# Order of the vector engine's work inside each trip of the key phase: row statistics against the low-half evictions

A Trainium2 kernel in raw Bass, reviewed for correctness before it was run.

## The reference

~~~python
import numpy as np
import jax
import jax.numpy as jnp
def _softmax(x, axis=-1):
    return jax.nn.softmax(x, axis=axis)
def _gelu(x):
    return jax.nn.gelu(x, approximate=True)
def _silu(x):
    return jax.nn.silu(x)
def _sigmoid(x):
    return jax.nn.sigmoid(x)
def _layernorm(x, axis=-1, eps=1e-05):
    m = jnp.mean(x, axis=axis, keepdims=True)
    v = jnp.var(x, axis=axis, keepdims=True)
    return (x - m) / jnp.sqrt(v + eps)
def _scatter_add(tgt, idx, src, axis=0):
    return tgt.at[idx].add(src)
def _segment_sum(src, seg, n):
    return jax.ops.segment_sum(src, seg, n)
kernel_name = 'mk_seq_preln_d1_jaxref_r4_ebba24'
def setup_inputs(seed: int=0):
    np.random.seed(seed)
    _w = jnp.asarray
    def _L0_attn_setup():
        import jax, jax.numpy as jnp
        import numpy as np
        EPS = 1e-05
        def layernorm(x, g, b):
            m = jnp.mean(x, axis=-1, keepdims=True)
            v = jnp.mean(jnp.square(x - m), axis=-1, keepdims=True)
            return (x - m) * jax.lax.rsqrt(v + EPS) * g + b
        def delta(x, gates_w, gates_b, lr_w, lr_b, out_w, out_b):
            N, T, C = x.shape
            qkv = x @ gates_w + gates_b
            q, k, v = jnp.split(qkv, 3, axis=-1)
            lr = x @ lr_w + lr_b
            k = k / jnp.linalg.norm(k, axis=-1, keepdims=True)
            K = jnp.tril(jnp.einsum('ntc,nsc->nts', k, k), k=-1)
            A = K + jnp.eye(T, dtype=x.dtype)
            u = jax.scipy.linalg.solve_triangular(A, v, lower=True)
            score = jnp.einsum('nsk,ntk->nst', q, k)
            y = jnp.einsum('nst,ntv->nsv', score, lr * u)
            return y @ out_w + out_b
        def mlp(x, w1, b1, w2, b2):
            return jax.nn.relu(x @ w1 + b1) @ w2 + b2
        N, T, C = (8, 512, 256)
        key = jax.random.key(seed)
        ks = jax.random.split(key, 16)
        s = 0.02
        return {'x': jax.random.normal(ks[0], (N, T, C), jnp.float32), 'dn_g': jnp.ones((C,), jnp.float32), 'dn_b': jnp.zeros((C,), jnp.float32), 'gates_w': jax.random.normal(ks[1], (C, 3 * C), jnp.float32) * s, 'gates_b': jnp.zeros((3 * C,), jnp.float32), 'lr_w': jax.random.normal(ks[2], (C, 1), jnp.float32) * s, 'lr_b': jnp.zeros((1,), jnp.float32), 'out_w': jax.random.normal(ks[3], (C, C), jnp.float32) * s, 'out_b': jnp.zeros((C,), jnp.float32), 'mn_g': jnp.ones((C,), jnp.float32), 'mn_b': jnp.zeros((C,), jnp.float32), 'w1': jax.random.normal(ks[4], (C, C), jnp.float32) * s, 'b1': jnp.zeros((C,), jnp.float32), 'w2': jax.random.normal(ks[5], (C, C), jnp.float32) * s, 'b2': jnp.zeros((C,), jnp.float32)}
    _L0_attn_in = _L0_attn_setup()
    def _L0_ffn_setup():
        import jax, jax.numpy as jnp
        import numpy as np
        DIM = 256
        HIDDEN = 768
        SCALE = 1.0 / 127.0
        def _dequant(w_int, dtype):
            return w_int.astype(dtype) * jnp.asarray(SCALE, dtype)
        key = jax.random.key(seed)
        k_x, k_g, k_u, k_d = jax.random.split(key, 4)
        x = jax.random.normal(k_x, (4, 512, DIM), dtype=jnp.float32)
        w_gate = jax.random.randint(k_g, (HIDDEN, DIM), -127, 128, dtype=jnp.int32)
        w_up = jax.random.randint(k_u, (HIDDEN, DIM), -127, 128, dtype=jnp.int32)
        w_down = jax.random.randint(k_d, (DIM, HIDDEN), -127, 128, dtype=jnp.int32)
        return {'x': x, 'w_gate': w_gate, 'w_up': w_up, 'w_down': w_down}
    _L0_ffn_in = _L0_ffn_setup()
    _d = {'L0_attn_x': _L0_attn_in['x'], 'L0_attn_dn_g': _L0_attn_in['dn_g'], 'L0_attn_dn_b': _L0_attn_in['dn_b'], 'L0_attn_gates_w': _L0_attn_in['gates_w'], 'L0_attn_gates_b': _L0_attn_in['gates_b'], 'L0_attn_lr_w': _L0_attn_in['lr_w'], 'L0_attn_lr_b': _L0_attn_in['lr_b'], 'L0_attn_out_w': _L0_attn_in['out_w'], 'L0_attn_out_b': _L0_attn_in['out_b'], 'L0_attn_mn_g': _L0_attn_in['mn_g'], 'L0_attn_mn_b': _L0_attn_in['mn_b'], 'L0_attn_w1': _L0_attn_in['w1'], 'L0_attn_b1': _L0_attn_in['b1'], 'L0_attn_w2': _L0_attn_in['w2'], 'L0_attn_b2': _L0_attn_in['b2'], 'L0_ffn_w_gate': _L0_ffn_in['w_gate'], 'L0_ffn_w_up': _L0_ffn_in['w_up'], 'L0_ffn_w_down': _L0_ffn_in['w_down']}
    _x0 = _d['L0_attn_x']
    _d['L0_attn_x'] = jax.random.normal(jax.random.fold_in(jax.random.key(seed), 1), (32, 512, 256), dtype=_x0.dtype)
    del _x0
    return _d
def reference(L0_attn_x, L0_attn_dn_g, L0_attn_dn_b, L0_attn_gates_w, L0_attn_gates_b, L0_attn_lr_w, L0_attn_lr_b, L0_attn_out_w, L0_attn_out_b, L0_attn_mn_g, L0_attn_mn_b, L0_attn_w1, L0_attn_b1, L0_attn_w2, L0_attn_b2, L0_ffn_w_gate, L0_ffn_w_up, L0_ffn_w_down):
    def _L0_attn_ref(x, dn_g, dn_b, gates_w, gates_b, lr_w, lr_b, out_w, out_b, mn_g, mn_b, w1, b1, w2, b2):
        import jax, jax.numpy as jnp
        import numpy as np
        EPS = 1e-05
        def layernorm(x, g, b):
            m = jnp.mean(x, axis=-1, keepdims=True)
            v = jnp.mean(jnp.square(x - m), axis=-1, keepdims=True)
            return (x - m) * jax.lax.rsqrt(v + EPS) * g + b
        def delta(x, gates_w, gates_b, lr_w, lr_b, out_w, out_b):
            N, T, C = x.shape
            qkv = x @ gates_w + gates_b
            q, k, v = jnp.split(qkv, 3, axis=-1)
            lr = x @ lr_w + lr_b
            k = k / jnp.linalg.norm(k, axis=-1, keepdims=True)
            K = jnp.tril(jnp.einsum('ntc,nsc->nts', k, k), k=-1)
            A = K + jnp.eye(T, dtype=x.dtype)
            u = jax.scipy.linalg.solve_triangular(A, v, lower=True)
            score = jnp.einsum('nsk,ntk->nst', q, k)
            y = jnp.einsum('nst,ntv->nsv', score, lr * u)
            return y @ out_w + out_b
        def mlp(x, w1, b1, w2, b2):
            return jax.nn.relu(x @ w1 + b1) @ w2 + b2
        x = x + delta(layernorm(x, dn_g, dn_b), gates_w, gates_b, lr_w, lr_b, out_w, out_b)
        x = x + mlp(layernorm(x, mn_g, mn_b), w1, b1, w2, b2)
        return x
    def _L0_ffn_ref(x, w_gate, w_up, w_down):
        import jax, jax.numpy as jnp
        import numpy as np
        DIM = 256
        HIDDEN = 768
        SCALE = 1.0 / 127.0
        def _dequant(w_int, dtype):
            return w_int.astype(dtype) * jnp.asarray(SCALE, dtype)
        wg = _dequant(w_gate, x.dtype)
        wu = _dequant(w_up, x.dtype)
        wd = _dequant(w_down, x.dtype)
        gate = jnp.einsum('bsd,hd->bsh', x, wg)
        up = jnp.einsum('bsd,hd->bsh', x, wu)
        h = jax.nn.silu(gate) * up
        return jnp.einsum('bsh,dh->bsd', h, wd)
    x = L0_attn_x
    x = x + _L0_attn_ref(_layernorm(x, axis=-1), L0_attn_dn_g, L0_attn_dn_b, L0_attn_gates_w, L0_attn_gates_b, L0_attn_lr_w, L0_attn_lr_b, L0_attn_out_w, L0_attn_out_b, L0_attn_mn_g, L0_attn_mn_b, L0_attn_w1, L0_attn_b1, L0_attn_w2, L0_attn_b2)
    x = x + _L0_ffn_ref(_layernorm(x, axis=-1), L0_ffn_w_gate, L0_ffn_w_up, L0_ffn_w_down)
    return x
_drawn_inputs = setup_inputs
def setup_inputs(seed=0):
    import zlib
    import numpy as np
    out = dict(_drawn_inputs(seed))
    spreads = {'L0_attn_dn_g': (1.0, 0.2),
     'L0_attn_dn_b': (0.0, 0.309),
     'L0_attn_gates_b': (0.0, 0.1),
     'L0_attn_out_b': (0.0, 0.1),
     'L0_attn_mn_g': (1.0, 0.6),
     'L0_attn_mn_b': (0.0, 0.8),
     'L0_attn_b1': (0.0, 0.556),
     'L0_attn_b2': (0.0, 0.1)}
    factors = {}
    for name, (base, spread) in spreads.items():
        noise = np.random.default_rng([zlib.crc32(name.encode()), seed]).standard_normal(out[name].shape)
        drawn = base * np.exp(spread * noise) if base else spread * noise
        out[name] = jnp.asarray(drawn.astype(out[name].dtype))
    for name, factor in factors.items():
        out[name] = (out[name] * factor).astype(out[name].dtype)
    return out
~~~

## The kernel before

This version passed the check below.

Parts that the change does not touch are left out, as marked.

~~~python
from contextlib import ExitStack
import concourse.bass as bass
from concourse import mybir
ALU = mybir.AluOpType
ACT = mybir.ActivationFunctionType
F32 = mybir.dt.float32
F32R = mybir.dt.float32r
I32 = mybir.dt.int32
P = 128
EPS = 1e-5
QUANT = 1.0 / 127.0
SUB = 32
A0, A1, A2, S0, FG, FU, FO0, FO1 = range(8)
def wait(eng, sem, value):
    if isinstance(value, int) and value <= 0:
        return
    eng.wait_ge(sem, value)
def delta_block_kernel(nc, x, dn_g, dn_b, gates_w, gates_b, lr_w, lr_b, out_w, out_b, mn_g, mn_b,
                       w1, b1, w2, b2, w_gate, w_up, w_down, out):
    NS, T, C = x.shape
    H = w_gate.shape[0]
    TB, CB, HB = T // P, C // P, H // P
    LOWER = TB * (TB - 1) // 2
    OFF = LOWER * P
    GCOL = {(1, 0): 0, (2, 0): P, (2, 1): 2 * P, (3, 0): 3 * P, (3, 1): 4 * P, (3, 2): 5 * P}
    GW = OFF + TB * P
    S_S, S_B, S_R1, S_SH, S_LR = range(5)
    NSUB = T // SUB
    GROUP = P // NSUB
    SLOTS = NS // GROUP
    QPB = P // SUB
    assert TB == 4 and CB == 2 and NS % GROUP == 0 and NS >= 3
    xhT_d = nc.dram_tensor("xhT_scratch", [NS, P, 2 * CB * T], F32, kind="Internal").ap()
    gg_d = nc.dram_tensor("gg_scratch", [NS, P, GW], F32, kind="Internal").ap()
    low_d = nc.dram_tensor("low_scratch", [NS * NSUB, SUB * SUB], F32, kind="Internal").ap()
    inv_d = nc.dram_tensor("inv_scratch", [NS * NSUB, SUB * SUB], F32, kind="Internal").ap()
    invT_d = nc.dram_tensor("invT_scratch", [NS * NSUB, SUB * SUB], F32, kind="Internal").ap()
# ... lines 38 to 45 left out
    INV_STEPS = 2 + 2 * (SUB - 1)
    with ExitStack() as ctx:
        def sb(name, shape, dt=F32, c=ctx):
            return c.enter_context(nc.sbuf_tensor(name, shape, dt))
        held = []
        def sem(name):
            held.append(nc.alloc_semaphore(name=name))
# ... lines 53 to 59 left out
        ps = ctx.enter_context(nc.psum_tensor("ps", [P, 8, 512], F32))
# ... lines 61 to 92 left out
        gg_out = [ctx.enter_context(nc.semaphore(f"gg_out{q}")) for q in range(2)]
        low_out = [ctx.enter_context(nc.semaphore(f"low_out{q}")) for q in range(2)]
# ... lines 95 to 100 left out
        ready = ctx.enter_context(nc.semaphore("ready"))
# ... lines 102 to 171 left out
        with ExitStack() as pre:
            KW = C + 2
            wall = sb("wallk", [P, CB, KW], c=pre)
            brow = sb("browk", [1, KW], c=pre)
            diff = sb("diff", [P, CB], c=pre)
            diff_bc = sb("diff_bc", [P, CB, P], c=pre)
            shift = sb("shiftk", [P, KW], c=pre)
            wfold = sb("wfoldk", [P, CB, KW], c=pre)
            wkT = sb("wkT", [P, CB, C], c=pre)
            s2 = pair("s", [P, CB, C], c=pre)
            pT = [sb(f"pT{q}", [P, 2, CB, 2 + T], F32R, c=pre) for q in range(2)]
            pT2 = [(t[:, 0, :, :], t[:, 1, :, :]) for t in pT]
            pads, loaded = sem("pads"), sem("loaded")
            ones_set, zeroed, minus = sem("ones_set"), sem("zeroed"), sem("minus")
            diff_done, diff_bc_done = sem("diff_done"), sem("diff_bc_done")
            shift_ps, shift_done, fold_done = sem("shift_ps"), sem("shift_done"), sem("fold_done")
            wkT_ps, wkT_ev, s_ps, s_hi, s_lo = sem("wkT_ps"), sem("wkT_ev"), sem("s_ps"), sem("s_hi"), sem("s_lo")
            lr_hi, lr_lo = sem("lr_hi"), sem("lr_lo")
            id_done, x32_zero = sem("id_done"), sem("x32_zero")
            T0, P0, G0 = 0, 2, 4
            def setup_sp(sp):
                load_x(sp, 0)
                with nc.allow_non_contiguous_dma(reason="a few columns, once"):
                    sp.dma_start(wall[:, :, 0:C], gates_v[:, :, C:2 * C]).then_inc(loaded, 16)
                    sp.dma_start(dcol[:, 0, :], col(dn_g)).then_inc(loaded, 16)
                    sp.dma_start(dcol[:, 1, :], col(dn_b)).then_inc(loaded, 16)
                    sp.dma_start(brow[:, 0:C], row(gates_b)[:, C:2 * C]).then_inc(loaded, 16)
                    sp.wait_ge(pads, 2)
                    sp.dma_start(wall[:, :, C:C + 1], lr_w.rearrange("(k p) o -> p k o", p=P)).then_inc(loaded, 16)
                    sp.dma_start(brow[:, C:C + 1], row(lr_b)).then_inc(loaded, 16)
            def setup_pool(pool):
                pool.memset(wall[:, :, C:KW], 0.0).then_inc(pads, 1)
                pool.memset(brow[:, C:KW], 0.0).then_inc(pads, 1)
                pool.memset(ones[:, :], 1.0).then_inc(ones_set, 1)
                pool.wait_ge(ones_set, 1)
                pool.affine_select(out=ident[:, :], in_=ones[:, :], compare_op=ALU.is_equal, fill=0.0,
                                   base=0, pattern=[[-1, P]], channel_multiplier=1).then_inc(id_done, 1)
                pool.memset(upper[:, :], 0.0).then_inc(zeroed, 1)
                pool.wait_ge(zeroed, 1)
                for a in range(QPB - 1):
                    pool.memset(upper[a * SUB:(a + 1) * SUB, (a + 1) * SUB:P], -1.0).then_inc(minus, 1)
                pool.wait_ge(minus, QPB - 1)
                pool.memset(eps4[:, :], EPS)
                pool.memset(mhalf4[:, :], -0.5)
                pool.memset(zero4[:, :], 0.0)
                pool.memset(one4[:, :], 1.0)
                pool.memset(x32[:, :, :], 0.0).then_inc(x32_zero, 1)
                pool.memset(xT32[:, :, :], 0.0).then_inc(x32_zero, 1)
                pool.wait_ge(x32_zero, 2)
                pool.wait_ge(id_done, 1)
            def setup_dve(dve):
                dve.wait_ge(ones_set, 1)
                dve.wait_ge(loaded, 6 * 16)
                dve.tensor_tensor(diff[:, :], dcol[:, 1, :], dcol[:, 0, :], ALU.subtract).then_inc(diff_done, 1)
                dve.wait_ge(diff_done, 1)
                for k in range(CB):
                    dve.tensor_scalar(diff_bc[:, k, :], ones[:, :], diff[:, k:k + 1], None,
                                      ALU.mult).then_inc(diff_bc_done, 1)
                dve.wait_ge(shift_done, 1)
                for k in range(CB):
                    dve.scalar_tensor_tensor(out=wfold[:, k, :], in0=wall[:, k, :], scalar=dcol[:, 0, k:k + 1],
                                             in1=shift[:, :], op0=ALU.mult, op1=ALU.add).then_inc(fold_done, 1)
            def setup_lr(dve):
                dve.wait_ge(fold_done, CB)
                for q in range(2):
                    dve.tensor_copy(pT2[q][0][:, :, 0:2], wfold[:, :, C:KW]).then_inc(lr_hi, 1)
                dve.wait_ge(lr_hi, 2)
                for q in range(2):
                    dve.tensor_tensor(pT2[q][1][:, :, 0:2], wfold[:, :, C:KW], pT2[q][0][:, :, 0:2].bitcast(F32),
                                      ALU.subtract).then_inc(lr_lo, 1)
            def s_bank():
                return ps[:, G0 + 1, :].rearrange("p (k c) -> p k c", c=C)
            def setup_s(dve):
                dve.wait_ge(s_hi, 1)
                dve.tensor_tensor(s2[1][:, :, :], s_bank(), s2[0][:, :, :].bitcast(F32), ALU.subtract).then_inc(s_lo, 1)
            def setup_act(act):
                act.wait_ge(shift_ps, 1)
                act.activation(shift[:, :], ps[:, P0, 0:KW], ACT.Copy, scale=1.0 / C).then_inc(shift_done, 1)
                act.wait_ge(wkT_ps, 1)
                act.activation(wkT[:, :, :], ps[:, G0, :].rearrange("p (k c) -> p k c", c=C), ACT.Copy).then_inc(wkT_ev, 1)
            def act_s(act):
                act.wait_ge(s_ps, 1)
                act.activation(s2[0][:, :, :], s_bank(), ACT.Copy).then_inc(s_hi, 1)
            def setup_pe(pe):
                pe.wait_ge(loaded, 6 * 16)
                pe.wait_ge(ones_set, 1)
                pe.wait_ge(diff_bc_done, CB)
                for k in range(CB):
                    pe.matmul(ps[:, P0, 0:KW], diff_bc[:, k, :], wall[:, k, :], start=(k == 0), stop=False)
                pe.matmul(ps[:, P0, 0:KW], ones[0:1, :], brow[:, :], start=False, stop=True).then_inc(shift_ps, 1)
                pe.wait_ge(id_done, 1)
                pe.wait_ge(fold_done, CB)
                for o in range(CB):
                    for k in range(CB):
                        mm = pe.transpose(ps[:, G0, o * C + k * P:o * C + (k + 1) * P], wfold[:, k, o * P:(o + 1) * P], ident[:, :])
                mm.then_inc(wkT_ps, 1)
                pe.wait_ge(wkT_ev, 1)
                for m in range(CB):
                    for o in range(CB):
                        mm = pe.matmul(ps[:, G0 + 1, m * C:(m + 1) * C], wkT[:, o, m * P:(m + 1) * P], wkT[:, o, :],
                                       start=(o == 0), stop=(o == CB - 1))
                mm.then_inc(s_ps, 1)
            xk = sb("xk", [P, 3, TB, C], c=pre)
            bst = sb("bst", [P, 2, TB, 6], c=pre)
            mv = sb("mv", [P, TB, 2], c=pre)
            lns = sb("lns", [P, 7, TB], c=pre)
            xhTk = [sb(f"xhTk{q}", [P, 2, CB, T], F32R, c=pre) for q in range(3)]
            xhTk2 = [(t[:, 0, :, :], t[:, 1, :, :]) for t in xhTk]
            x_in, xhT_out = sems("x_in", 3), sem("xhT_out")
            bn_done, bn_copied = sem("bn_done"), sem("bn_copied")
            mv_done, ln_done, xh_done = sem("mv_done"), sem("ln_done"), sem("xh_done")
            lstep, ln_half = sems("lstep", 8), sem("ln_half")
            xhT_ps, xhT_hi, xhT_lo = sems("xhT_ps", CB), sems("xhT_hi", CB), sems("xhT_lo", CB)
            pT_ps, pT_hi, pT_lo = sems("pT_ps", CB), sems("pT_hi", CB), sems("pT_lo", CB)
            g_ps, g_act, g_dve = sem("g_ps"), sem("g_act"), sem("g_dve")
            def load_x(sp, n):
                sp.dma_start(xk[:, n % 3, :, :], x_v[n]).then_inc(x_in[n % 3], 16)
            def store_xhT(sp, n):
                for k in range(CB):
                    sp.wait_ge(xhT_lo[k], n + 1)
                sp.dma_start(xhT_d[n], xhTk[n % 3][:, :, :, :].bitcast(F32).rearrange("p h k t -> p (h k t)")).then_inc(xhT_out, 16)
            def store_gram(sp, n):
                sp.wait_ge(g_act, n + 1)
                sp.wait_ge(g_dve, n + 1)
                for a in range(QPB):
                    sp.dma_start(low_v[n][a], ggk[n % 2][a * SUB:(a + 1) * SUB, OFF:GW].rearrange("p (j c) -> p j c", c=P)
                                 [:, :, a * SUB:(a + 1) * SUB]).then_inc(low_out[n % 2], 16)
                sp.dma_start(gg_d[n], ggk[n % 2]).then_inc(gg_out[n % 2], 16)
            def keys_sp(sp):
                for n in range(1, 3):
                    load_x(sp, n)
                sp.wait_ge(xh_done, 1)
                load_x(sp, 3)
                store_xhT(sp, 0)
                for n in range(NS):
                    if n >= 2:
                        store_gram(sp, n - 2)
                    if n + 4 < NS:
                        sp.wait_ge(xh_done, n + 2)
                        load_x(sp, n + 4)
                    if n + 1 < NS:
                        store_xhT(sp, n + 1)
                    if n < 4:
                        load_weights(sp, n)
                    if n == GROUP + 2:
                        load_low(sp)
                    if n == INV_LAST + 1:
                        store_inv(sp)
                    if n == INV_LAST + 2:
                        load_first(sp)
            def stats(dve, n):
                dve.wait_ge(x_in[n % 3], 16 * (n // 3 + 1))
                wait(dve, ln_done, n)
                for j in range(TB):
                    bn = dve.bn_stats(bst[:, 0, j, :], xk[:, n % 3, j, :])
                bn.then_inc(bn_done, 1)
                dve.wait_ge(bn_done, n + 1)
                dve.tensor_copy(bst[:, 1, :, :], bst[:, 0, :, :]).then_inc(bn_copied, 1)
                dve.wait_ge(bn_copied, n + 1)
                for j in range(TB):
                    agg = dve.bn_aggr(mv[:, j, :], bst[:, 1, j, :])
                agg.then_inc(mv_done, 1)
            def dve_xhT(dve, n):
                for k in range(CB):
                    dve.wait_ge(xhT_hi[k], n + 1)
                    dve.tensor_tensor(xhTk2[n % 3][1][:, k, :], ps[:, T0 + k, :], xhTk2[n % 3][0][:, k, :].bitcast(F32),
                                      ALU.subtract).then_inc(xhT_lo[k], 1)
            def dve_pT(dve, n):
                for k in range(CB):
                    dve.wait_ge(pT_hi[k], n + 1)
                    dve.tensor_tensor(pT2[n % 2][1][:, k, 2:2 + T], ps[:, P0 + k, :], pT2[n % 2][0][:, k, 2:2 + T].bitcast(F32),
                                      ALU.subtract).then_inc(pT_lo[k], 1)
            grams = ps[:, G0:G0 + TB, :]
            def blocks(n):
                return ggk[n % 2].rearrange("p (j c) -> p j c", c=P)
            def stored(eng, n):
                wait(eng, gg_out[n % 2], 16 * (n // 2))
                wait(eng, low_out[n % 2], 16 * QPB * (n // 2))
            def act_g(act, n):
                act.wait_ge(g_ps, n + 1)
                stored(act, n)
                act.activation(ggk[n % 2][:, P:P + 2 * C].rearrange("p (j c) -> p j c", c=C), grams[:, 2:4, 2:2 + C], ACT.Copy)
                act.activation(blocks(n)[:, LOWER + 2, :], grams[:, 2, 2 + C:2 + C + P], ACT.Copy)
                act.activation(scal[:, n, S_LR, 2:4].unsqueeze(2), grams[:, 2:4, 0:1], ACT.Copy).then_inc(g_act, 1)
            def dve_g(dve, n):
                dve.wait_ge(g_ps, n + 1)
                stored(dve, n)
                dve.tensor_copy(blocks(n)[:, 0:LOWER + 2:LOWER + 1, :], grams[:, 1, 2:2 + C].rearrange("p (j c) -> p j c", c=P))
                dve.tensor_copy(blocks(n)[:, LOWER - 1:LOWER + 4:4, :],
                                grams[:, 0, 2 + P:2 + P + C].rearrange("p (j c) -> p j c", c=P))
                dve.tensor_copy(blocks(n)[:, LOWER, :], grams[:, 0, 2:2 + P])
                dve.tensor_copy(scal[:, n, S_LR, 0:2].unsqueeze(2), grams[:, 0:2, 0:1]).then_inc(g_dve, 1)
            def keys_dve(dve):
                stats(dve, 0)
                setup_dve(dve)
                stats(dve, 1)
                setup_s(dve)
                dve_xhT(dve, 0)
                setup_lr(dve)
                stats(dve, 2)
                for n in range(NS):
                    if n >= 2:
                        dve_g(dve, n - 2)
                    if n + 3 < NS:
                        stats(dve, n + 3)
                    dve_pT(dve, n)
                    if n + 1 < NS:
                        dve_xhT(dve, n + 1)
                    prep_dve(dve, n - PREP)
                    if n == INV_FIRST - 1:
                        for q in range(2):
                            invert_step(dve, lanes0, 0, q)
                dve_g(dve, NS - 2)
                dve_g(dve, NS - 1)
            def act_xhT(act, n):
                wait(act, xhT_out, 16 * (n - 2))
                for k in range(CB):
                    act.wait_ge(xhT_ps[k], n + 1)
                    act.activation(xhTk2[n % 3][0][:, k, :], ps[:, T0 + k, :], ACT.Copy).then_inc(xhT_hi[k], 1)
            def act_pT(act, n):
                for k in range(CB):
                    act.wait_ge(pT_ps[k], n + 1)
                    act.activation(pT2[n % 2][0][:, k, 2:2 + T], ps[:, P0 + k, :], ACT.Copy).then_inc(pT_hi[k], 1)
            def make_xh(act, n):
                act.wait_ge(ln_done, n + 1)
                for k in range(CB):
                    wait(act, xhT_ps[k], n)
                for j in range(TB):
                    op = act.activation(xh[:, j, :], xk[:, n % 3, j, :], ACT.Identity,
                                        scale=scal[:, n, S_S, j:j + 1], bias=scal[:, n, S_B, j:j + 1])
                op.then_inc(xh_done, 1)
            def keys_act(act):
                make_xh(act, 0)
                act_s(act)
                act_xhT(act, 0)
                make_xh(act, 1)
                for n in range(NS):
                    if n >= 2:
                        act_g(act, n - 2)
                    act_pT(act, n)
                    if n + 1 < NS:
                        act_xhT(act, n + 1)
                    if n + 2 < NS:
                        make_xh(act, n + 2)
                    prep_act(act, n - PREP)
                act_g(act, NS - 2)
                act_g(act, NS - 1)
            def norms(pool, n):
                m, v = mv[:, :, 0], mv[:, :, 1]
                L = [lns[:, q, :] for q in range(7)]
                s_, b_, r1, sh = (scal[:, n, q, :] for q in (S_S, S_B, S_R1, S_SH))
                steps = [(L[0], v, eps4[:, :], ALU.add), (r1, L[0], mhalf4[:, :], ALU.pow),
                         (L[1], r1, r1, ALU.mult), (L[2], L[1], v, ALU.mult), (L[3], L[2], eps4[:, :], ALU.add),
                         (L[4], L[3], mhalf4[:, :], ALU.pow), (s_, L[4], r1, ALU.mult),
                         (L[5], s_, m, ALU.mult)]
                pool.wait_ge(mv_done, n + 1)
                for q, (o, a, b, op) in enumerate(steps):
                    pool.tensor_tensor(o, a, b, op).then_inc(lstep[q], 1)
                    pool.wait_ge(lstep[q], n + 1)
                pool.tensor_tensor(b_, one4[:, :], L[5], ALU.subtract)
                pool.tensor_tensor(L[6], m, r1, ALU.mult).then_inc(ln_half, 1)
                pool.wait_ge(ln_half, n + 1)
                pool.tensor_tensor(sh, zero4[:, :], L[6], ALU.subtract).then_inc(ln_done, 1)
            def keys_pool(pool):
                for n in range(3):
                    norms(pool, n)
                for n in range(NS):
                    if n + 3 < NS:
                        norms(pool, n + 3)
                    prep_pool(pool, n - PREP)
                    if n == INV_FIRST - 2:
                        invert_start(pool, lanes0, 0)
                    for q in range(2 + INV_EACH * (n - INV_FIRST), 2 + INV_EACH * (n - INV_FIRST + 1)):
                        if 2 <= q < INV_STEPS:
                            invert_step(pool, lanes0, 0, q)
                        elif q == INV_STEPS:
                            invert_flip(pool, lanes0, 0, flipped0)
                key_scales(pool, 0, first_in, 16 * FIRST, first_rho, 1)
            def pe_xhT(pe, n):
                pe.wait_ge(xh_done, n + 1)
                for k in range(CB):
                    wait(pe, xhT_lo[k], n)
                prep_evicted(pe, n - 2 - PREP)
                for k in range(CB):
                    for j in range(TB):
                        mm = pe.transpose(ps[:, T0 + k, j * P:(j + 1) * P], xh[:, j, k * P:(k + 1) * P], ident[:, :])
                    mm.then_inc(xhT_ps[k], 1)
            def pe_pT(pe, n):
                for m in range(CB):
                    wait(pe, pT_lo[m], n)
                    split_matmul(pe, ps[:, P0 + m, :], s2, [(slice(None), k, slice(m * P, (m + 1) * P)) for k in range(CB)],
                                 xhTk2[n % 3], [(slice(None), k, slice(None)) for k in range(CB)], True, True,
                                 before=None if m else lambda k: pe.wait_ge(xhT_lo[k], n + 1)).then_inc(pT_ps[m], 1)
            def pe_gram(pe, n):
                wait(pe, g_act, n)
                wait(pe, g_dve, n)
                def row(j, bank, at, c0, w, before=None):
                    return split_matmul(pe, ps[:, G0 + bank, at:at + w],
                                        xhTk2[n % 3], [(slice(None), k, slice(j * P, (j + 1) * P)) for k in range(CB)],
                                        pT2[n % 2], [(slice(None), k, slice(c0, c0 + w)) for k in range(CB)], True, True,
                                        before=before)
                row(3, 3, 0, 0, 2 + C, lambda k: pe.wait_ge(pT_lo[k], n + 1))
                row(2, 2, 0, 0, 2 + C + P)
                row(1, 1, 0, 0, 2 + C)
                row(0, 0, 0, 0, 2 + P)
                row(3, 0, 2 + P, 2 + C, C).then_inc(g_ps, 1)
            def keys_pe(pe):
                pe_xhT(pe, 0)
                pe.wait_ge(s_lo, 1)
                for n in range(NS):
                    pe_pT(pe, n)
                    if n + 1 < NS:
                        pe_xhT(pe, n + 1)
                    if n == 1:
                        pe.wait_ge(lr_lo, 2)
                    if n >= 1:
                        pe_gram(pe, n - 1)
                    prep_pe(pe, n - PREP)
                pe_gram(pe, NS - 1)
            lanes0 = (sb("low0", [P, SUB * SUB], c=pre), sb("inv0", [P, SUB * SUB], c=pre),
                      sb("tmp0", [P, SUB // 2 * SUB // 2], c=pre)) + lane_sems("_first")
            inv_out, first_in, first_rho = sem("inv_out_first"), sem("first_in"), sems("first_rho", 3)
            FIRST = 2 * QPB + 4
            INV_FIRST, INV_EACH = GROUP + 4, 4
            INV_LAST = INV_FIRST + (INV_STEPS - 2) // INV_EACH
            flipped0 = sem("flipped_first")
            assert INV_LAST + 2 < NS
            QV = 2 * C
            wqv = sb("wqv", [P, CB, QV], c=pre)
            bqv = sb("bqv", [1, QV], c=pre)
            mcol = sb("mcol", [P, 3, CB], c=pre)
            wo = sb("wo", [P, CB, C], c=pre)
            w1raw = sb("w1raw", [P, CB, C], c=pre)
            borow = sb("borow", [P, C], c=pre)
            wgi = sb("wgi", [P, HB, C], I32, c=pre)
            wui = sb("wui", [P, HB, C], I32, c=pre)
            wdi = sb("wdi", [P, CB, H], I32, c=pre)
            wgf, wuf, wdf = wgi[:, :, :].bitcast(F32), wui[:, :, :].bitcast(F32), wdi[:, :, :].bitcast(F32)
            shift_qv = sb("shift", [P, QV], c=pre)
            wscaled = sb("wscaled", [P, CB, QV], c=pre)
            wfold_qv = sb("wfold", [P, CB, QV], c=pre)
            wvT = sb("wvT", [P, CB, C], c=pre)
            wqT = sb("wqT", [P, CB, C], c=pre)
            wvo = sb("wvo", [P, CB, C], c=pre)
            wqk = sb("wqk", [P, CB, C], c=pre)
            w1f = sb("w1f", [P, CB, C], c=pre)
            w2f = sb("w2f", [P, CB, C], c=pre)
            b1w = sb("b1w", [P, CB], c=pre)
            w_loaded, ints_in, ints_f = sem("w_loaded"), sem("ints_in"), sem("ints_f")
            scaled = sem("scaled")
            w_shift_ps, w_shift_done, w_fold_done = sem("w_shift_ps"), sem("w_shift_done"), sem("w_fold_done")
            tq_ps, tq_done, vo_ps, vo_done = sem("tq_ps"), sem("tq_done"), sem("vo_ps"), sem("vo_done")
            qk_ps, qk_done = sem("qk_ps"), sem("qk_done")
            b1_ps, b1_sb, b1_done, w1_done, bo_done = sem("b1_ps"), sem("b1_sb"), sem("b1_done"), sem("w1_done"), sem("bo_done")
            w_split_hi, w_split_done, wt_ps, wt_ev = sem("w_split_hi"), sem("w_split_done"), sem("wt_ps"), sem("wt_ev")
            LOADS = 11
            whole = ((w2f, w22, None, 0), (w1f, w12, w1_done, CB), (wqk, wqk2, qk_done, 1), (wvo, wvo2, vo_done, 1))
            PREP = 6
            FFN_AT, FFN_STEPS = 6, 3 * HB * CB // 4
            def piece(q):
                return ps[:, T0 + 1, q * P:(q + 1) * P]
            pieces = ps[:, T0 + 1, :].rearrange("p (q c) -> p q c", c=P)
            def four(t):
                return t.rearrange("p (q c) -> p q c", c=P)
            def load_low(sp):
                lows_stored(sp, GROUP)
                sp.dma_start(lanes0[0][:, :], low_slot[0]).then_inc(lanes0[3], 16)
            def store_inv(sp):
                sp.wait_ge(flipped0, 1)
                sp.dma_start(inv_slot[0], lanes0[1][:, :]).then_inc(inv_out, 16)
                sp.dma_start(invT_slot[0], lanes0[0][:, :]).then_inc(inv_out, 16)
            def load_weights(sp, part):
                small = (
                    (wqv[:, :, 0:C], gates_v[:, :, 0:C]), (wqv[:, :, C:QV], gates_v[:, :, 2 * C:3 * C]),
                    (bqv[:, 0:C], row(gates_b)[:, 0:C]), (bqv[:, C:QV], row(gates_b)[:, 2 * C:3 * C]),
                    (mcol[:, 0, :], col(mn_g)), (mcol[:, 1, :], col(mn_b)), (mcol[:, 2, :], col(b1)),
                    (wo[:, :, :], out_w.rearrange("(k p) o -> p k o", p=P)),
                    (w1raw[:, :, :], w1.rearrange("(k p) o -> p k o", p=P)),
                    (w2f[:, :, :], w2.rearrange("(k p) o -> p k o", p=P)),
                    (borow[:, :], row(out_b).partition_broadcast(P)),
                )
                assert len(small) == LOADS
                if part == 0:
                    with nc.allow_non_contiguous_dma(reason="a few columns, once"):
                        for dst, src in small:
                            sp.dma_start(dst, src).then_inc(w_loaded, 16)
                    sp.dma_start(b2_bc[:, :], row(b2).partition_broadcast(P)).then_inc(ints_in, 16)
                else:
                    dst, src = ((wgi, w_gate.rearrange("(h p) c -> p h c", p=P)),
                                (wui, w_up.rearrange("(h p) c -> p h c", p=P)),
                                (wdi, w_down.rearrange("(k p) h -> p k h", p=P)))[part - 1]
                    sp.dma_start(dst[:, :, :], src).then_inc(ints_in, 16)
            def load_first(sp):
                sp.wait_ge(gg_out[0], 16)
                sp.dma_start(gg[:, :], gg_d[0]).then_inc(first_in, 16)
                load_diag(sp, 0, first_in)
                sp.wait_ge(xhT_out, 16)
                sp.dma_start(xhT[:, :, :, :].bitcast(F32).rearrange("p h k t -> p (h k t)"), xhT_d[0]).then_inc(first_in, 16)
                sp.dma_start(xt[:, :, :], x_v[0]).then_inc(first_in, 16)
                sp.wait_ge(inv_out, 32)
                sp.wait_ge(x32_zero, 2)
                for t, v in ((x32, inv_v), (xT32, invT_v)):
                    for a in range(QPB):
                        sp.dma_start(t[a * SUB:(a + 1) * SUB, :, a * SUB:(a + 1) * SUB], v[0][a]).then_inc(first_in, 16)
            def finish_sp(sp):
                sp.wait_ge(xhT_out, 16 * NS)
                sp.wait_ge(w_loaded, LOADS * 16)
                sp.wait_ge(ints_in, 64)
                sp.wait_ge(first_in, 16 * FIRST)
# ... lines 581 to 718 left out
        with ExitStack() as mc:
# ... lines 720 to 723 left out
            HALF = P // 2
            REST = P - SUB
# ... lines 726 to 749 left out
            INV_EACH = 10
# ... lines 751 to 1351 left out
_INS = ['L0_attn_x', 'L0_attn_dn_g', 'L0_attn_dn_b', 'L0_attn_gates_w', 'L0_attn_gates_b', 'L0_attn_lr_w',
        'L0_attn_lr_b', 'L0_attn_out_w', 'L0_attn_out_b', 'L0_attn_mn_g', 'L0_attn_mn_b', 'L0_attn_w1', 'L0_attn_b1',
        'L0_attn_w2', 'L0_attn_b2', 'L0_ffn_w_gate', 'L0_ffn_w_up', 'L0_ffn_w_down']
def kernel(**inputs):
# ... lines 1356 to 1361 left out
    for name in _INS:
        a = _np.ascontiguousarray(inputs[name])
        arrays[f"in_{name}_dram"] = a
        args.append(nc.dram_tensor(f"in_{name}_dram", a.shape, _mybir.dt.from_np(a.dtype), kind="ExternalInput").ap())
    shape = arrays["in_L0_attn_x_dram"].shape
    args.append(nc.dram_tensor("out_0_dram", shape, _mybir.dt.float32, kind="ExternalOutput").ap())
# ... lines 1368 to 1371 left out
~~~

## The change

In each trip of `keys_dve`, two evictions that the tensor engine waits for, `dve_pT(n)` and `dve_xhT(n + 1)`, should not queue behind the layer-norm statistics of a sequence three trips ahead. The statistics call `stats(dve, n + 3)` therefore moves behind both evictions and still stands before `prep_dve`. Arithmetic, buffers and semaphore counts stay as they were; only the vector engine's program order changes.

~~~diff
--- before.py
+++ after.py
@@ -371,13 +371,13 @@
                 stats(dve, 2)
                 for n in range(NS):
                     if n >= 2:
                         dve_g(dve, n - 2)
-                    if n + 3 < NS:
-                        stats(dve, n + 3)
                     dve_pT(dve, n)
                     if n + 1 < NS:
                         dve_xhT(dve, n + 1)
+                    if n + 3 < NS:
+                        stats(dve, n + 3)
                     prep_dve(dve, n - PREP)
                     if n == INV_FIRST - 1:
                         for q in range(2):
                             invert_step(dve, lanes0, 0, q)
~~~

## The check

The check is the build for the chip, then a run in the instruction-level simulator with its race detector on. The run must end, and the outputs must be finite and agree with the reference within bounds. The ways it can end:

A. it passes
B. a data race: two accesses to the same memory (SBUF, PSUM or DRAM) that nothing orders, a PSUM bank conflict among them
C. a semaphore race: a wait that different increments can meet, or an increment or clear that is not ordered with a wait and can change what the wait sees
D. deadlock or hang: instructions wait on each other for ever, whether the build finds the cycle, the simulator stops, or the run times out
E. NaN or inf turns up in an output or on the way
F. wrong values: finite, but they differ from the reference by more than the check allows
G. a read of memory that was never written or still holds another tile's data, or an access out of bounds
H. the build refuses the kernel: no space, an operand or instruction that the hardware rules do not allow, or a check of the builder such as low-precision accumulation
I. the chip stops the program with an error

## The review, before the run

The move drops the program order stats(n+3) → pT(n), xhT(n+1) and adds the reverse. Two questions follow: can pT(n) or xhT(n+1) depend on stats(n+3), and did anything rely on the dropped order?

**Deadlock.**
- `dve_pT(n)` waits for `pT_hi`, from `act_pT(n)`, which waits for `pe_pT(n)`. That needs `pT_lo` >= n and `xhT_lo` >= n+1, both from vector trip n-1 or earlier.
- `dve_xhT(n+1)` waits for `act_xhT(n+1)`, then `pe_xhT(n+1)`, which needs `xh_done` >= n+2. That is `make_xh(n+1)`, which needs `ln_done` >= n+2, so `norms(n+1)` and stats(n+1). The new order issues stats(n+1) in trip n-2, so two trips of slack remain.
- `pe_xhT(n+1)` also calls `prep_evicted` with n-1-PREP. That is work of trip n-1, whose Pool part follows `norms(n+2)` and hence stats(n+2). Stats(n+2) now ends trip n-1 but still precedes `prep_dve` there.
- stats(n+3) needs `load_x(n+3)`. SP issues it in trip n-1 after `xh_done` >= n+1, which `make_xh(n)` supplies in ACT trip n-2.
- First trip: stats(0..2) precede the loop. `make_xh(2)` needs stats(2) and no later statistics call, and stats(3) needs `load_x(3)`, gated by `xh_done` >= 1.
- First inversion: `INV_FIRST` is 12. Pool calls `invert_start` in trip 10 after `norms(13)`. `load_low` stands in SP trip 10 behind `xhT_lo` >= 12, from vector trip 10. The vector inversion steps in trip 11 still follow stats(14). No cycle.
- Tail: stats(31) runs at n=28, and trips 29 to 31 are unchanged.

**`xk`, three slots.** `load_x(n+4)` overwrites the slot of n+1 after `xh_done` >= n+2. That implies `make_xh(n+1)`, `ln_done`, `mv_done` and therefore the reads in stats(n+1). This chain does not use `xhT_lo` or `pT_lo`, so their weaker meaning costs nothing.

**`bst`, `mv`.** `wait(dve, ln_done, n)` inside `stats` still holds the next write until Pool has read `mv`. `bn_done` and `bn_copied` still separate the write, copy and aggregate steps. One statistics call per n, in the same sequence, leaves all counts unchanged.

**`xhTk` low half, three slots.** The write at n+1 waits for `xhT_hi`. ACT raised that after `xhT_out` reached 16*(n-1), so the store of n-2 is covered, and after `xhT_ps`, which follows gram(n-2) on the tensor engine. The `x_in` and `ln_done` waits in `stats` were never part of this order.

**`pT`, two slots.** gram(n-2) precedes `pe_pT(n)` on the tensor engine, and `pT_ps` → `pT_hi` carries that to the vector engine. The learning-rate columns 0:2 are disjoint from `2:2 + T`.

**PSUM.** Banks 0–1 and 2–3 are refilled only after `xhT_lo` and `pT_lo`. The gram evictions read banks 4–5 on VectorE and 6–7 on ScalarE. The Trainium skill's PSUM page forbids two engines in one bank and quadrant together; no new pairing appears. Prep pieces share bank 1, but `prep_dve` still follows `dve_xhT`, and the matching `prep_pe` call is unmoved.

**Same-engine hazards.** The waits in `stats` also synchronised the vector engine with itself. Nothing in `dve_pT` or `dve_xhT` reads what `dve_g` wrote: the latter writes `ggk` and `scal`. `prep_dve` now follows those self-waits more closely than before.

**Semaphores.** `ln_done`, `mv_done`, `xhT_lo` and `pT_lo` each have one producing engine. `xhT_out` is one semaphore for stores that may overlap, and the old version had this exposure too. Before the move, `xhT_lo` carried one later `x_in` completion, but even that did not prove the preceding store complete.

**Numerics, shapes, initialisation.** Instructions and operands are identical, so none of these changes.

Least trust: the bodies of the `prep_*` functions, which are not shown. Trouble would need a prep step of trip n-1 on ACT or PE to wait for Pool work of trip n or later, which nothing shown suggests.

Chances: A 93%, B 1.5%, C 1.5%, D 2.5%, E 0.2%, F 0.5%, G 0.4%, H 0.3%, I 0.1%.

Forecast: A.

## The result

The version failed with a semaphore race.

~~~text
SemaphoreRace: Activation (I-2309) waits for semaphore $127 xhT_out >= 16, which can be met by SP (I-66) (incremented it to 16) and also by SP (I-88) (incremented it to 48): on hardware the wait may pass after either.
~~~

## The repair

A later version passed the same check. Against the failing version:

~~~diff
--- before.py
+++ after.py
@@ -271,31 +271,31 @@
                         mm = pe.matmul(ps[:, G0 + 1, m * C:(m + 1) * C], wkT[:, o, m * P:(m + 1) * P], wkT[:, o, :],
                                        start=(o == 0), stop=(o == CB - 1))
                 mm.then_inc(s_ps, 1)
             xk = sb("xk", [P, 3, TB, C], c=pre)
             bst = sb("bst", [P, 2, TB, 6], c=pre)
             mv = sb("mv", [P, TB, 2], c=pre)
             lns = sb("lns", [P, 7, TB], c=pre)
             xhTk = [sb(f"xhTk{q}", [P, 2, CB, T], F32R, c=pre) for q in range(3)]
             xhTk2 = [(t[:, 0, :, :], t[:, 1, :, :]) for t in xhTk]
-            x_in, xhT_out = sems("x_in", 3), sem("xhT_out")
+            x_in, xhT_out = sems("x_in", 3), sems("xhT_out", 3)
             bn_done, bn_copied = sem("bn_done"), sem("bn_copied")
             mv_done, ln_done, xh_done = sem("mv_done"), sem("ln_done"), sem("xh_done")
             lstep, ln_half = sems("lstep", 8), sem("ln_half")
             xhT_ps, xhT_hi, xhT_lo = sems("xhT_ps", CB), sems("xhT_hi", CB), sems("xhT_lo", CB)
             pT_ps, pT_hi, pT_lo = sems("pT_ps", CB), sems("pT_hi", CB), sems("pT_lo", CB)
             g_ps, g_act, g_dve = sem("g_ps"), sem("g_act"), sem("g_dve")
             def load_x(sp, n):
                 sp.dma_start(xk[:, n % 3, :, :], x_v[n]).then_inc(x_in[n % 3], 16)
             def store_xhT(sp, n):
                 for k in range(CB):
                     sp.wait_ge(xhT_lo[k], n + 1)
-                sp.dma_start(xhT_d[n], xhTk[n % 3][:, :, :, :].bitcast(F32).rearrange("p h k t -> p (h k t)")).then_inc(xhT_out, 16)
+                sp.dma_start(xhT_d[n], xhTk[n % 3][:, :, :, :].bitcast(F32).rearrange("p h k t -> p (h k t)")).then_inc(xhT_out[n % 3], 16)
             def store_gram(sp, n):
                 sp.wait_ge(g_act, n + 1)
                 sp.wait_ge(g_dve, n + 1)
                 for a in range(QPB):
                     sp.dma_start(low_v[n][a], ggk[n % 2][a * SUB:(a + 1) * SUB, OFF:GW].rearrange("p (j c) -> p j c", c=P)
                                  [:, :, a * SUB:(a + 1) * SUB]).then_inc(low_out[n % 2], 16)
                 sp.dma_start(gg_d[n], ggk[n % 2]).then_inc(gg_out[n % 2], 16)
             def keys_sp(sp):
                 for n in range(1, 3):
@@ -378,19 +378,19 @@
                     if n + 3 < NS:
                         stats(dve, n + 3)
                     prep_dve(dve, n - PREP)
                     if n == INV_FIRST - 1:
                         for q in range(2):
                             invert_step(dve, lanes0, 0, q)
                 dve_g(dve, NS - 2)
                 dve_g(dve, NS - 1)
             def act_xhT(act, n):
-                wait(act, xhT_out, 16 * (n - 2))
+                wait(act, xhT_out[n % 3], 16 * (n // 3))
                 for k in range(CB):
                     act.wait_ge(xhT_ps[k], n + 1)
                     act.activation(xhTk2[n % 3][0][:, k, :], ps[:, T0 + k, :], ACT.Copy).then_inc(xhT_hi[k], 1)
             def act_pT(act, n):
                 for k in range(CB):
                     act.wait_ge(pT_ps[k], n + 1)
                     act.activation(pT2[n % 2][0][:, k, 2:2 + T], ps[:, P0 + k, :], ACT.Copy).then_inc(pT_hi[k], 1)
             def make_xh(act, n):
                 act.wait_ge(ln_done, n + 1)
@@ -559,28 +559,29 @@
                 else:
                     dst, src = ((wgi, w_gate.rearrange("(h p) c -> p h c", p=P)),
                                 (wui, w_up.rearrange("(h p) c -> p h c", p=P)),
                                 (wdi, w_down.rearrange("(k p) h -> p k h", p=P)))[part - 1]
                     sp.dma_start(dst[:, :, :], src).then_inc(ints_in, 16)
             def load_first(sp):
                 sp.wait_ge(gg_out[0], 16)
                 sp.dma_start(gg[:, :], gg_d[0]).then_inc(first_in, 16)
                 load_diag(sp, 0, first_in)
-                sp.wait_ge(xhT_out, 16)
+                sp.wait_ge(xhT_out[0], 16)
                 sp.dma_start(xhT[:, :, :, :].bitcast(F32).rearrange("p h k t -> p (h k t)"), xhT_d[0]).then_inc(first_in, 16)
                 sp.dma_start(xt[:, :, :], x_v[0]).then_inc(first_in, 16)
                 sp.wait_ge(inv_out, 32)
                 sp.wait_ge(x32_zero, 2)
                 for t, v in ((x32, inv_v), (xT32, invT_v)):
                     for a in range(QPB):
                         sp.dma_start(t[a * SUB:(a + 1) * SUB, :, a * SUB:(a + 1) * SUB], v[0][a]).then_inc(first_in, 16)
             def finish_sp(sp):
-                sp.wait_ge(xhT_out, 16 * NS)
+                for q in range(3):
+                    sp.wait_ge(xhT_out[q], 16 * ((NS + 2 - q) // 3))
                 sp.wait_ge(w_loaded, LOADS * 16)
                 sp.wait_ge(ints_in, 64)
                 sp.wait_ge(first_in, 16 * FIRST)
                 for n in range(NS - 2, NS):
                     store_gram(sp, n)
             def prep_dve(dve, q):
                 if 0 <= q < 3:
                     dst, src = ((wgf, wgi), (wuf, wui), (wdf, wdi))[q]
                     dve.wait_ge(ints_in, 64)
~~~

## Why

**The wait.** `wait(act, xhT_out, 16 * (n - 2))` has the value 16 only at n = 3. That is `act_xhT(act, 3)` in Activation trip 2. It guards slot 0 of `xhTk`, which store 0 may still be reading.

**The two increments.** Take SP's program as numbered consecutively, with I-66 as store 0. What follows counts out as:
- I-67: wait on `xh_done`
- I-68: `load_x(4)`
- I-69 and I-70: two waits
- I-71: store 1
- I-72 to I-83: the 12 DMAs of `load_weights(sp, 0)`
- I-84: wait
- I-85: `load_x(5)`
- I-86 and I-87: two waits
- I-88: store 2

So I-66 and I-88 are stores 0 and 2, which fits the counts 16 and 48. Store 2 needs `xhT_lo` >= 3. Nothing makes it wait for Activation's wait, so stores 0, 1 and 2 can be in flight together on one semaphore.

**Why the old order passed.**
1. In Activation trip 2, `act_pT(2)` stands before `act_xhT(3)`. It waits for `pT_ps` >= 3, from `pe_pT(2)`.
2. `pe_pT(2)` waits for `xhT_lo` >= 3, from `dve_xhT(2)` in vector trip 1.
3. In the old order `stats(4)` stood before `dve_xhT(2)` in that trip and waited for `x_in[1]` >= 32, the end of `load_x(4)`.
4. SP issues `load_x(4)` after store 0, on the same queue.

Store 2 hung on the same chain. By the Trainium skill's DMA page, a semaphore write lands only after every earlier write of its DMA engine. If the load uses all 16 engines, its full count therefore implies that store 0 has landed. The Activation wait was then already met by store 0 when it was reached.

**What the move removed.** The last statistics call before `dve_xhT(2)` is now `stats(3)`, hence `load_x(3)`, which SP issues before store 0. No printed path orders store 0 before the wait any more.

By the same count n = 4 is exposed too: it needs store 1, and the latest load known to be complete is `load_x(4)`, issued before store 1. From n = 5 on, `act_g(n - 3)` precedes the wait and waits through `stored` for gram store n - 5, which SP issues after store n - 3. This was not run apart from the first report.

**The repair.** `sems("xhT_out", 3)`, the `.then_inc(xhT_out[n % 3], 16)` and `wait(act, xhT_out[n % 3], 16 * (n // 3))` give each slot its own semaphore. At n = 3 only store 0 can have raised `xhT_out[0]`. Store 3 needs `xhT_lo` >= 4, hence `xhT_hi` >= 4, which Activation raises after this very wait. This cures the race and no longer leans on a load of another tensor.

The lines in `load_first` and `finish_sp` follow from the split. The final counts for NS = 32 are 11, 11 and 10 stores, which match the residues. The new place of `stats` is kept, and no line of the repair is unrelated.

**Not settled.** The checker's exact rule is not shown, in particular why it names store 2 and not store 1 (I-71). That it counted the completion of `load_x(4)` as proof of store 0 is inferred from the old version's pass.

## On a chip

Yes, it can do harm: the Trainium skill's DMA page says that each engine adds its own +1 and that two DMAs in flight on one semaphore can fill the count before the first has landed. Activation could then overwrite slot 0 of `xhTk` while store 0 still reads it, so that `xhT_d[0]`, which `load_first` reads later, would hold part of sequence 3, finite and wrong. This rests on that page and the code; no chip run is shown.

## The review in hindsight

The review saw the shared semaphore and passed over it: "`xhT_out` is one semaphore for stores that may overlap, and the old version had this exposure too." It went on: "Before the move, `xhT_lo` carried one later `x_in` completion, but even that did not prove the preceding store complete."

Read as the store just before store 2, that tested the wrong store: store 1 was indeed unproven. But the wait in `act_xhT(3)` needs only store 0, two behind store 2, and `load_x(4)` is issued after store 0.

The same slip stands under `xhTk`: "The `x_in` and `ln_done` waits in `stats` were never part of this order." The `x_in` wait was. The chain runs `x_in` → `stats(4)` → `dve_xhT(2)` → `xhT_lo` → `pe_pT(2)` → `act_pT(2)` → `act_xhT(3)`, and it can be read off the printed lines.

Accepting `xhT_out` as proof in "ACT raised that after `xhT_out` reached 16*(n-1), so the store of n-2 is covered" took the total count as naming particular stores. Asking which stores could be in flight at n = 3, where `stored` still waits for nothing, would have shown three candidates for a count of 16. C received 1.5%.

The deadlock analysis and the other buffer arguments are not contradicted by the run.

## What to carry to other kernels

When an instruction with a wait in it is moved, list what every later semaphore increment on that engine used to carry, and look for waits elsewhere that leaned on it unseen. Where several DMAs in flight raise one semaphore, a count below their full sum does not say which of them finished; give each buffer slot its own semaphore, and check that the slot's next DMA cannot be issued before the wait on the previous one has passed. Check the first trips separately, because the waits for reused buffers that later supply an order are still skipped there.
